# A change to a kernel

A Trainium2 kernel in raw Bass for eight cores. Each change is traced through the code before it is run; then its result is given, and at the end why.

## The inputs

From the reference program:

~~~python
kernel_name = 'mk_macaron_d1_jaxref_r4_ed0a50'
~~~

The reference program's inputs, by name, type and shape, before any split over the cores:

~~~text
L0_attn_x: float32 [8, 1024, 256]
L0_attn_W_Q: float32 [512, 256]
L0_attn_W_K: float32 [512, 256]
L0_attn_W_V: float32 [512, 256]
L0_attn_W_g_w: float32 [512, 256]
L0_attn_W_g_b: float32 [512]
L0_attn_W_O: float32 [256, 512]
L0_attn_decay_log: float32 [8]
L0_ffn_W_r: float32 [256, 256]
L0_ffn_W_k: float32 [256, 256]
L0_ffn_W_v: float32 [256, 256]
L0_ffn_mu_r: float32 [256]
L0_ffn_mu_k: float32 [256]
~~~

## The kernel

This version passes the check below. Parts that the changes do not touch are left out, as marked.

~~~python
from contextlib import ExitStack
import concourse.bass as bass
import concourse.mybir as mybir
import numpy as np
F32 = mybir.dt.float32
F32R = mybir.dt.float32r
ACT = mybir.ActivationFunctionType
ALU = mybir.AluOpType
CORES = 8
P = 128
HALF = P // 2
BLOCKS = 4
MOVED = 6
Z = 2
GT = Z * P
RING = 4
LN_EPS = 1e-5
DEN_EPS = 1e-6
DIRECT = {"k": 2, "r": 0, "v": 2}
PE_ORDER = """
warm:3 warm:11 turn:0 warm:1 ffn_k:0a ffn_k:0b turn:1 ffn_r:0 ffn_v:0a ffn_v:0b turn:2 ffn_k:1 ffn_r:1 ffn_v:1
b_turn:0 turn:3 ffn_k:2 ffn_r:2 q:0 k:0 ffn_k:3 q:1 k:1 ffn_v:2 g:0 ffn_r:3 g:1 b_turn:1 scores:0 v:0 v:1 q:2 k:2 v:2
# ... lines 23 to 28 left out
ACT_ORDER = """
# ... lines 30 to 42 left out
DVE_ORDER = """
# ... lines 44 to 58 left out
"""
POOL_ORDER = """
rstd:0 w_low:fk rstd:1 mix_r_low:0 rstd:2 residual:0b mix_r_low:1 b_rstd:0 rstd:3 mix_r_low:2 w_low:k square_low:2
b_rstd:1 q_decay:0 b_rstd:2 square_low:3 residual:3 q_decay:1 s_decay:1 k_decay:1 b_rstd:3 q_decay:3 k_decay:2
q_decay:4 k_decay:3 s_decay:2 y_low:0 s_decay:3 y_low:1 q_decay:5 y_low:2 rstd:4 s_decay:4 s_decay:5 k_decay:5
s_decay:6 q_decay:7 y_low:3 k_decay:6 y_low:4 rstd:5 y_low:5 mix_k_low:5 y_low:6 rstd:6 y_low:7b mix_r_low:5 rstd:7
mix_k_low:6 mix_k_low:7a mix_k_low:7b residual:4 square_low:7a residual:6 residual:7a
"""
SP_ORDER = """
k_out:0 k_out:1 k_in:0 k_in:1 k_out:2 k_out:3 k_in:2 y_move:0 k_in:3 k_out:4 k_out:5 y_move:1 k_in:4 y_move:2 k_in:5
k_out:6 y_move:3 k_out:7 y_move:4 k_in:6 y_move:5 k_in:7
"""
def steps(order):
    for token in order.split():
        step, n = token.split(":")
        if n[-1] in "ab" and n[:-1].isdigit():
            yield step, (int(n[:-1]), "ab".index(n[-1]))
        else:
            yield step, (int(n) if n.isdigit() else n,)
TILES = [(step, *n) for step, n in steps(PE_ORDER) if step not in ("warm", "scores", "numer")]
def done(n, half=None):
    return 2 * n + (2 if half is None else half + 1)
def split_before(m, j):
    return max(j - DIRECT[m], 0)
def worth(half):
    return 2 if half is None else 1
def earlier(n, half=None):
    return done(n, half) - worth(half)
def parts(half):
    return slice(0, 2) if half is None else slice(half, half + 1)
def build_program(nc, T, D, HD, H):
    DK = HD // H
    KT = D // P
    PT = HD // P
    V1 = DK + 1
    NG = T // GT
    NC = T // P
    assert T % GT == 0 and D == 2 * P and HD == 4 * P and DK == 64 and H == 2 * PT
    wshape = {"fk": (KT, D), "fr": (KT, D), "fv": (KT, D), "q": (KT, HD), "k": (KT, HD), "g": (KT, HD),
              "v": (KT, HD), "o": (PT, D)}
    x_d = nc.dram_tensor("x", [NG, P, Z, D], F32, kind="ExternalInput").ap()
    w_d = {n: nc.dram_tensor(f"w_{n}", [P, k, m], F32, kind="ExternalInput").ap() for n, (k, m) in wshape.items()}
    SMALL = 2 * KT + PT + H + PT
    small_d = nc.dram_tensor("small", [P, SMALL], F32, kind="ExternalInput").ap()
    out_d = nc.dram_tensor("out", [NC, P, D], F32, kind="ExternalOutput").ap()
    yf_d = nc.dram_tensor("yf_d", [NC, PT, P, P], F32, kind="Internal").ap()
    kf_d = nc.dram_tensor("kf_d", [NC, PT, P, P], F32, kind="Internal").ap()
    with ExitStack() as ctx:
        def sb(name, shape, dt=F32):
            return ctx.enter_context(nc.sbuf_tensor(name, shape, dt))
        def pair(name, shape, dt=F32):
            return [sb(f"{name}{i}", shape, dt) for i in range(2)]
        def sem(name):
            return ctx.enter_context(nc.semaphore(name))
        ring = [ctx.enter_context(nc.psum_tensor(f"ring{b}", [P, 512], F32)) for b in range(RING)]
        ps_qk = [ctx.enter_context(nc.psum_tensor(f"ps_qk{e}", [P, PT, P], F32)) for e in range(2)]
        ps_num = ctx.enter_context(nc.psum_tensor("ps_num", [P, 2, 512], F32))
        ident = sb("ident", [P, P])
# ... lines 117 to 130 left out
        dmask = sb("dmask", [P, PT, 2, P])
# ... lines 132 to 134 left out
        X = sb("X", [P, NC, D])
        NLN = 3 * NG
# ... lines 137 to 146 left out
        mixl = {m: pair(f"mixl_{m}", [P, KT, GT], F32R) for m in "kr"}
        ksq = pair("ksq", [P, KT, GT])
        ksh, ksl = pair("ksh", [P, KT, GT], F32R), pair("ksl", [P, KT, GT], F32R)
        fout = pair("fout", [P, Z, D])
        xn_b = sb("xn_b", [P, Z, D])
        xth, xtl = pair("xth", [P, KT, GT], F32R), pair("xtl", [P, KT, GT], F32R)
        ex = {m: sb(f"ex_{m}", [P, 2, GT]) for m in "qk"}
        qk = {m: pair(f"phi_{m}", [P, PT, GT]) for m in "qk"}
        qd = pair("qd", [P, PT, GT])
        gate = pair("gate", [P, PT, GT])
        kd = sb("kd", [P, HD])
        kt = pair("kt", [P, PT, P])
        vv = [sb(f"vv{i}", [P, H, V1]) for i in range(4)]
        at = sb("at", [P, PT, 2, P])
        S = pair("S", [P, PT, V1])
        Sd = sb("Sd", [P, PT, V1])
        den, rden = sb("den", [P, 2, PT]), sb("rden", [P, 2, PT])
        y = sb("y", [P, HD])
        yt = sb("yt", [P, PT, P])
        yg = sb("yg", [P, PT, P])
        yh, yl = pair("yh", [P, PT, P], F32R), pair("yl", [P, PT, P], F32R)
        raw_ = sb("raw_", [P, 3, KT, D])
        raw = {n: raw_[:, i, :, :] for i, n in enumerate(("fk", "fr", "fv"))}
        kf = raw_[:, 0:2, :, :].rearrange("p a k m -> p (a k) m")
        yf = raw_[:, 2, :, :].rearrange("p k m -> p (k m)")
        flat = {"q": qk["q"][1], "k": qk["k"][1], "g": gate[1], "v": qd[1], "o": at, **raw}
        def staged(n):
            t = flat[n]
            f = t[:, :] if len(t.shape) == 2 else t[:, :, :].rearrange("p a b -> p (a b)") if len(t.shape) == 3 else \
                t[:, :, :, :].rearrange("p a b c -> p (a b c)")
            return f.rearrange("p (k m) -> p k m", k=wshape[n][0])
        factor = {n: {"o": 0.5}.get(n, 1.0) for n in wshape}
        s_x = [sem(f"s_x{g}") for g in range(NG)]
# ... lines 180 to 190 left out
        s_relu, s_ks, s_ksh, s_ksl, s_fgate, s_fout, s_res = [
            sem("s_" + n) for n in ("relu", "ks", "ksh", "ksl", "fgate", "fout", "res")]
        s_xth, s_xtl = sem("s_xth"), sem("s_xtl")
        s_neg, s_ex, s_phi = [{m: sem(f"s_{n}_{m}") for m in "qk"} for n in ("neg", "ex", "phi")]
        s_qd, s_gate, s_vv, s_kd, s_qk, s_at, s_num = [
            sem("s_" + n) for n in ("qd", "gate", "vv", "kd", "qk", "at", "num")]
        s_Sd, s_S, s_den, s_rden, s_y, s_yg, s_yh, s_yl, s_bres = [
            sem("s_" + n) for n in ("Sd", "S", "den", "rden", "y", "yg", "yh", "yl", "bres")]
        s_kflip = sem("s_kflip")
        s_kf, s_kt = [[sem(f"s_{n}{c}") for c in range(NC)] for n in ("kf", "kt")]
        s_yflip = sem("s_yflip")
        s_yf, s_yt = [[sem(f"s_{n}{c}") for c in range(NC)] for n in ("yf", "yt")]
        bank_of = {t: (i % RING, i // RING + 1) for i, t in enumerate(TILES)}
        def part_of(step, n, half):
            if half is None:
                return (step, n) if (step, n) in bank_of else (step, n, 1)
            return (step, n, half) if (step, n, half) in bank_of else (step, n)
        def tile(step, n, half=None):
            return ring[bank_of[part_of(step, n, half)][0]]
        def filled(step, n, half=None):
            b, count = bank_of[part_of(step, n, half)]
            return ready[b], count
        def filling(step, n, half=None):
            return ready[bank_of[part_of(step, n, half)][0]], 1
# ... lines 215 to 218 left out
        def emptied(step, n, half=None):
            i = TILES.index(part_of(step, n, half))
            if i < RING:
                return s_ident, 2
            before, *m = TILES[i - RING]
            return last_reader[before], done(*m) if before in halved else m[0] + 1
        act_norms = {key: [n for name, (n, *_) in steps(ACT_ORDER) if name == step] for key, step in (("f", "norm"), ("b", "b_norm"))}
        def group(j):
            g = j % NG
            return g, slice(Z * g, Z * g + Z)
        def of(c):
            return c // Z % 2, slice(c % Z * P, c % Z * P + P)
        def pairs_of(half):
            return slice(2 * parts(half).start, 2 * parts(half).stop)
        block = ctx.enter_context(nc.Block())
        @block.sync
        def _(sp):
            def load_x(g):
                sp.dma_start(X[:, Z * g:Z * g + Z, :], x_d[g]).then_inc(s_x[g], 16)
            def load_w(n):
                sp.dma_start(staged(n), w_d[n]).then_inc(s_w[n], 16)
            for z in range(Z):
                sp.dma_start(X[:, z, :], x_d[0, :, z, :]).then_inc(s_x0[z], 16)
            sp.dma_start(small[:, :], small_d).then_inc(s_small, 16)
            load_w("fk")
            load_w("fr")
            load_x(1)
            load_w("fv")
            load_x(2)
            for n in ("k", "q", "v"):
                load_w(n)
            load_x(3)
            for n in ("g", "o"):
                load_w(n)
            def k_out(i):
                g, z = divmod(i, Z)
                sp.wait_ge(s_kflip, 2 * g + 2)
                sp.dma_start(kf_d[i].rearrange("d p c -> p d c"), kf[:, :, z * P:(z + 1) * P]).then_inc(s_kf[i], 16)
            def woven(t):
                return t.rearrange("d (b j) (m e) -> (j m) (d b) e", b=BLOCKS, m=BLOCKS)
            def k_in(c):
                sp.wait_ge(s_kf[c], 16)
                if c >= 2:
                    sp.wait_ge(s_kd, c - 1)
                sp.dma_start(kt[c % 2][:, :, :].rearrange("p d (b e) -> p (d b) e", b=BLOCKS), woven(kf_d[c])).then_inc(s_kt[c], 16)
            def y_move(c):
                sp.wait_ge(s_yflip, c + 1)
                sp.dma_start(yf_d[c].rearrange("d p c -> p d c"), yf.rearrange("p (d c) -> p d c", d=PT)).then_inc(s_yf[c], 16)
                sp.wait_ge(s_yf[c], 16)
                if c:
                    sp.wait_ge(s_yg, done(c - 1))
                sp.dma_start(yt[:, :, :].rearrange("p d (b e) -> p (d b) e", b=BLOCKS), woven(yf_d[c])).then_inc(s_yt[c], 16)
            for step, n in steps(SP_ORDER):
                {"k_out": k_out, "k_in": k_in, "y_move": y_move}[step](*n)
            for c in range(NC):
                sp.wait_ge(s_res, done(NG + c // Z, c % Z))
                sp.dma_start(out_d[c], X[:, c, :]).then_inc(s_out[c], 16)
            for c in range(NC):
                sp.wait_ge(s_out[c], 16)
        def w_low(eng, n):
            eng.wait_ge(s_wh[n], 1)
            if factor[n] == 1.0:
                eng.tensor_tensor(wl[n][:, :, :], staged(n), wh[n][:, :, :].bitcast(F32), ALU.subtract).then_inc(s_wl[n], 1)
            else:
                eng.scalar_tensor_tensor(wl[n][:, :, :], staged(n), factor[n], wh[n][:, :, :].bitcast(F32),
                                         ALU.mult, ALU.subtract).then_inc(s_wl[n], 1)
        def mix_low(eng, m, j, half=None):
            k = parts(half)
            n = split_before(m, j)
            eng.wait_ge(s_mixh[m], done(n, half))
            if earlier(n, half):
                eng.wait_ge(s_mixl[m], earlier(n, half))
            eng.tensor_tensor(mixl[m][j % 2][:, k, :], mix[m][j % 2][:, k, :], mixh[m][j % 2][:, k, :].bitcast(F32),
                              ALU.subtract).then_inc(s_mixl[m], worth(half))
        def square_low(eng, j, half=None):
            d = parts(half)
            n = split_before("v", j)
            eng.wait_ge(s_ksh, done(n, half))
            if earlier(n, half):
                eng.wait_ge(s_ksl, earlier(n, half))
            eng.tensor_tensor(ksl[j % 2][:, d, :], ksq[j % 2][:, d, :], ksh[j % 2][:, d, :].bitcast(F32),
                              ALU.subtract).then_inc(s_ksl, worth(half))
        def residual(eng, j, half=None):
            g, _ = group(j)
            z = parts(half)
            chunks = slice(Z * g + z.start, Z * g + z.stop)
            eng.wait_ge(s_fout, done(j, half))
            if earlier(j, half):
                eng.wait_ge(s_res, earlier(j, half))
            eng.tensor_tensor(X[:, chunks, :], X[:, chunks, :], fout[j % 2][:, z, :], ALU.add).then_inc(s_res, worth(half))
        def q_decay(eng, i):
            g, d = divmod(i, 2)
# ... lines 311 to 314 left out
                eng.wait_ge(s_qd, i)
            if g == 1:
                eng.wait_ge(s_wl["v"], 1)
            if g >= 2:
                eng.wait_ge(s_num, Z * (g - 1))
            eng.tensor_tensor(qd[g % 2][:, pairs, :].rearrange("p d (z t) -> p d z t", z=Z),
                              qk["q"][g % 2][:, pairs, :].rearrange("p d (z t) -> p d z t", z=Z),
                              power[:, pairs, 1:P + 1].unsqueeze(2).broadcast_to([P, 2, Z, P]), ALU.mult).then_inc(s_qd, 1)
        def y_low(eng, c, half=None):
            d = pairs_of(half)
            eng.wait_ge(s_yh, done(c, half))
            if earlier(c, half):
                eng.wait_ge(s_yl, earlier(c, half))
            eng.tensor_tensor(yl[c % 2][:, d, :], yg[:, d, :], yh[c % 2][:, d, :].bitcast(F32), ALU.subtract).then_inc(s_yl, worth(half))
        def k_decay(eng, c):
            eng.wait_ge(s_kt[c], 16)
            eng.wait_ge(s_mask, 2)
            if c:
                eng.wait_ge(s_kd, c)
            if c:
                eng.wait_ge(*filled("state", c - 1))
            eng.tensor_tensor(kd[:, :].rearrange("p (d e i) -> p d e i", d=PT, e=2),
                              kt[c % 2][:, :, :].rearrange("p d (e i) -> p d e i", e=2),
                              dmask[:, :, :, P - 1:P].to_broadcast((P, PT, 2, DK)), ALU.mult).then_inc(s_kd, 1)
        @block.gpsimd
        def _(pool):
            pool.memset(ident[:, :], 0.0).then_inc(s_ident, 1)
            pool.wait_ge(s_ident, 1)
            pool.affine_select(out=ident[:, :], in_=ident[:, :], compare_op=ALU.not_equal, fill=1.0,
                               base=0, pattern=[[-1, P]], channel_multiplier=1).then_inc(s_ident, 1)
            pool.memset(ln_eps[:, :], LN_EPS).then_inc(s_const, 1)
            pool.memset(m_half[:, :], -0.5).then_inc(s_const, 1)
            pool.memset(m_one[:, :], -1.0).then_inc(s_const, 1)
            pool.memset(xt[:, :, 0:1], 0.0).then_inc(s_const, 1)
            pool.memset(power[:, :, 0:1], 1.0).then_inc(s_const, 1)
            for b in range(2):
                pool.memset(S[b][:, :, :], 0.0).then_inc(s_const, 1)
            for b in range(4):
                pool.memset(vv[b][:, :, DK:V1], 1.0).then_inc(s_const, 1)
            pool.wait_ge(s_const, 11)
            def rstd_of(key, n, at_):
                if n:
                    pool.wait_ge(s_moments[key], n + 1)
                    pool.tensor_tensor(ve[:, at_, :], mv[:, at_, :, 1], ln_eps[:, :], ALU.add).then_inc(s_ve[key], 1)
                pool.wait_ge(s_ve[key], n + 1)
                pool.tensor_tensor(rs[:, at_, :], ve[:, at_, :], m_half[:, :], ALU.pow).then_inc(s_rstd[key], 1)
                if n in act_norms[key]:
                    pool.tensor_tensor(minus[:, at_, :], mv[:, at_, :, 0], m_one[:, :], ALU.mult).then_inc(s_minus[key], 1)
                    pool.wait_ge(s_minus[key], act_norms[key].index(n) + 1)
                    pool.wait_ge(s_rstd[key], n + 1)
                    pool.tensor_tensor(nm[:, at_, :], minus[:, at_, :], rs[:, at_, :], ALU.mult).then_inc(s_nm[key], 1)
            def state_decay(c):
                pool.wait_ge(s_S, c)
                pool.wait_ge(s_power, 1)
                pool.tensor_tensor(Sd[:, :, :], S[c % 2][:, :, :], power[:, :, P:P + 1].to_broadcast((P, PT, V1)),
                                   ALU.mult).then_inc(s_Sd, 1)
            does = {
                "rstd": lambda j: rstd_of("f", j, j), "b_rstd": lambda g: rstd_of("b", g, 2 * NG + g), "s_decay": state_decay,
                "w_low": lambda n: w_low(pool, n), "mix_k_low": lambda j, h=None: mix_low(pool, "k", j, h),
                "mix_r_low": lambda j, h=None: mix_low(pool, "r", j, h), "square_low": lambda j, h=None: square_low(pool, j, h),
                "residual": lambda j, h=None: residual(pool, j, h), "q_decay": lambda i: q_decay(pool, i),
                "y_low": lambda c, h=None: y_low(pool, c, h), "k_decay": lambda c: k_decay(pool, c),
            }
            for step, n in steps(POOL_ORDER):
                does[step](*n)
        @block.scalar
        def _(act):
            def decays(_):
                act.wait_ge(s_small, 16)
                act.activation(gammas[:, :], logits, ACT.Exp, scale=-1.0).then_inc(s_decay, 1)
                act.activation(half_b[:, :], b_gate, ACT.Copy, scale=0.5).then_inc(s_hb, 1)
            def w_high(n):
                act.wait_ge(s_w[n], 16)
                act.activation(wh[n][:, :, :], staged(n), ACT.Copy, scale=factor[n]).then_inc(s_wh[n], 1)
            def norm(key, n, at_, g, xn):
                act.wait_ge(s_nm[key], act_norms[key].index(n) + 1)
                for z in range(Z):
                    last = act.activation(xn[:, z, :], X[:, Z * g + z, :], ACT.Identity, bias=nm[:, at_, z:z + 1], scale=rs[:, at_, z:z + 1])
                last.then_inc(s_norm[key], 2)
            def norm_f(j):
                g, _ = group(j)
                if j:
                    act.wait_ge(s_norm["f"], done(j - 1))
                if j >= 2:
                    act.wait_ge(*filled("turn", j - 2))
                norm("f", j, j, g, xn_f[j % 2])
            def norm_b(g):
                if g:
                    act.wait_ge(s_norm["b"], done(g - 1))
                    act.wait_ge(*filled("b_turn", g - 1))
                norm("b", g, 2 * NG + g, g, xn_b)
            def rests(_=None):
                act.wait_ge(s_small, 16)
                act.activation(rest[:, :], small[:, 0:2 * KT], ACT.Copy, bias=1.0, scale=-1.0).then_inc(s_rest, 1)
            def turned(j, half=None):
                g, _ = group(j)
                k = parts(half)
                act.wait_ge(*filled("turn", j))
                if j >= NG:
                    for m in "kr":
                        act.wait_ge(s_prev[m], done(j - 3))
                act.activation(xt[:, k, 1 + g * GT:1 + (g + 1) * GT], tile("turn", j)[:, :].rearrange("p (k t) -> p k t", k=KT)[:, k, :],
                               ACT.Copy).then_inc(s_turned, worth(half))
            def previous(m, j, half=None):
                g, _ = group(j)
                share = restk if m == "k" else restr
                act.wait_ge(s_turned, done(j, half))
                act.wait_ge(s_rest, 1)
                act.wait_ge(s_const, 11)
                if 2 <= j < 2 + DIRECT[m]:
                    act.wait_ge(*filled("ffn_" + m, j - 2))
                elif j >= 2:
                    act.wait_ge(s_mixl[m], done(split_before(m, j - 2)))
                for k in range(KT)[parts(half)]:
                    last = act.activation(mix[m][j % 2][:, k, :], xt[:, k, g * GT:(g + 1) * GT], ACT.Copy, scale=share[:, k:k + 1])
                last.then_inc(s_prev[m], worth(half))
            def mix_high(m, j, half=None):
                k = parts(half)
                act.wait_ge(s_mix[m], done(j, half))
                if j >= 2 + DIRECT[m]:
                    act.wait_ge(*filled("ffn_" + m, j - 2))
                act.activation(mixh[m][j % 2][:, k, :], mix[m][j % 2][:, k, :], ACT.Copy).then_inc(s_mixh[m], worth(half))
            def relu(j, half=None):
                d = parts(half)
                act.wait_ge(*filled("ffn_k", j, half))
                if 2 <= j < 2 + DIRECT["v"]:
                    act.wait_ge(*filled("ffn_v", j - 2))
                elif j >= 2:
                    act.wait_ge(s_ksl, done(split_before("v", j - 2)))
                act.activation(ksq[j % 2][:, d, :], tile("ffn_k", j, half)[:, :].rearrange("p (d t) -> p d t", d=KT)[:, d, :],
                               ACT.Relu, scale=0.25).then_inc(s_relu, worth(half))
            def square(j, half=None):
                d = parts(half)
                act.wait_ge(s_relu, done(j, half))
                if earlier(j, half):
                    act.wait_ge(s_ks, earlier(j, half))
                act.activation(ksq[j % 2][:, d, :], ksq[j % 2][:, d, :], ACT.Square, scale=2.0).then_inc(s_ks, worth(half))
            def square_high(j, half=None):
                d = parts(half)
                act.wait_ge(s_ks, done(j, half))
                if j >= 2 + DIRECT["v"]:
                    act.wait_ge(*filled("ffn_v", j - 2))
                act.activation(ksh[j % 2][:, d, :], ksq[j % 2][:, d, :], ACT.Copy).then_inc(s_ksh, worth(half))
            def ffn_gate(j):
                act.wait_ge(*filled("ffn_r", j))
                if j >= 2:
                    act.wait_ge(s_res, done(j - 2))
                act.activation(fout[j % 2][:, :, :], tile("ffn_r", j)[:, :].rearrange("p (z d) -> p z d", z=Z), ACT.Tanh,
                               scale=0.5).then_inc(s_fgate, 1)
            def x_high(g):
                act.wait_ge(*filled("b_turn", g))
                if g >= 2:
                    for m in "qkgv":
                        act.wait_ge(*filled(m, 2 * (g - 2) + 1))
                act.activation(xth[g % 2][:, :, :], tile("b_turn", g)[:, :].rearrange("p (k t) -> p k t", k=KT), ACT.Copy).then_inc(s_xth, 1)
            def negative(m, i):
                act.wait_ge(*filled(m, i))
                if i:
                    act.wait_ge(s_phi[m], i)
                act.activation(ex[m][:, :, :], tile(m, i)[:, :].rearrange("p (d t) -> p d t", d=2), ACT.Relu, scale=-1.0).then_inc(s_neg[m], 1)
            def exp(m, i):
                act.wait_ge(s_neg[m], i + 1)
                act.activation(ex[m][:, :, :], ex[m][:, :, :], ACT.Exp, scale=-1.0).then_inc(s_ex[m], 1)
            def gates(i):
                g, h = divmod(i, 2)
                act.wait_ge(*filled("g", i))
                act.wait_ge(s_hb, 1)
                if g == 1:
                    act.wait_ge(s_wl["g"], 1)
                if g >= 2:
                    act.wait_ge(s_yg, done(Z * (g - 1) - 1))
                for dd in range(2):
                    d = 2 * h + dd
                    last = act.activation(gate[g % 2][:, d, :], tile("g", i)[:, dd * GT:(dd + 1) * GT], ACT.Tanh,
                                          bias=half_b[:, d:d + 1], scale=0.5)
                last.then_inc(s_gate, 1)
            def values(c):
                act.wait_ge(*filled("v", c))
                act.wait_ge(s_const, 11)
                if c >= 4:
                    act.wait_ge(s_num, c - 3)
                    act.wait_ge(*filled("state", c - 4))
                act.activation(vv[c % 4][:, :, 0:DK], tile("v", c)[:, :].rearrange("p (h e) -> p h e", h=H), ACT.Copy).then_inc(s_vv, 1)
            def y_high(c, half=None):
                d = pairs_of(half)
                act.wait_ge(s_yg, done(c, half))
                if c >= 2:
                    act.wait_ge(*filled("project", c - 2))
                act.activation(yh[c % 2][:, d, :], yg[:, d, :], ACT.Copy).then_inc(s_yh, worth(half))
            does = {
                "decays": decays, "rests": rests, "w_high": w_high, "turned": turned,
                "prev_k": lambda j, h=None: previous("k", j, h), "prev_r": lambda j, h=None: previous("r", j, h), "mix_k_high": lambda j, h=None: mix_high("k", j, h),
                "mix_r_high": lambda j, h=None: mix_high("r", j, h), "relu": relu, "square": square, "square_high": square_high,
                "norm": norm_f, "b_norm": norm_b, "ffn_gate": ffn_gate,
                "x_high": x_high, "q_neg": lambda i: negative("q", i), "k_neg": lambda i: negative("k", i),
                "q_exp": lambda i: exp("q", i), "k_exp": lambda i: exp("k", i), "gates": gates, "values": values, "y_high": y_high,
            }
            for step, n in steps(ACT_ORDER):
                does[step](*n)
        @block.vector
        def _(dve):
            dve.memset(blank[:, :], 0.0).then_inc(s_blank, 1)
            def decays(_):
                dve.wait_ge(s_decay, 1)
                dve.tensor_scalar(gammas[:, :], gammas[:, :], 1.0, None, ALU.add).then_inc(s_decay, 1)
                dve.wait_ge(s_decay, 2)
                dve.reciprocal(gammas[:, :], gammas[:, :]).then_inc(s_decay, 1)
            def mask(half):
                dve.wait_ge(s_decay, 3)
                dve.wait_ge(s_ident, 2)
                for h in range(half * PT, half * PT + PT):
                    last = dve.tensor_tensor_scan(dmask[:, h // 2, h % 2, :], gam[:, h:h + 1].to_broadcast((P, P)), ident[:, :],
                                                  0.0, ALU.mult, ALU.add)
                last.then_inc(s_mask, 1)
            def powers(_):
                dve.wait_ge(s_decay, 3)
                dve.wait_ge(s_const, 11)
                zeros = S[0][:, :, :].rearrange("p d v -> p (d v)")[:, 0:P]
                for d in range(PT):
                    last = dve.tensor_tensor_scan(power[:, d, 1:P + 1], gamp[:, d:d + 1].to_broadcast((P, P)), zeros,
                                                  1.0, ALU.mult, ALU.add)
                last.then_inc(s_power, 1)
            def stats(j, half=None):
                g, _ = group(j)
                if j == 0:
                    for z in range(Z)[parts(half)]:
                        dve.wait_ge(s_x0[z], 16)
                elif j < NG:
                    dve.wait_ge(s_x[g], 16)
                else:
                    dve.wait_ge(s_bres, Z * g + parts(half).stop)
                stats_of("f", j, g, half)
            def b_stats(g, half=None):
                dve.wait_ge(s_res, done(g, half))
                stats_of("b", 2 * NG + g, g, half)
            def stats_of(key, at_, g, half):
                for z in range(Z)[parts(half)]:
                    last = dve.bn_stats(bn[:, at_, z, :], X[:, Z * g + z, :])
                last.then_inc(s_stats[key], worth(half))
            def moments(key, n, at_):
                dve.wait_ge(s_stats[key], done(n))
                for z in range(Z):
                    last = dve.bn_aggr(mv[:, at_, z, :], bn[:, at_, z, :])
                last.then_inc(s_moments[key], 1)
                if n == 0:
                    dve.wait_ge(s_moments[key], 1)
                    dve.tensor_scalar(ve[:, at_, :], mv[:, at_, :, 1], LN_EPS, None, ALU.add).then_inc(s_ve[key], 1)
            def norm(key, n, at_, g, xn, half=None):
                dve.wait_ge(s_rstd[key], n + 1)
                for z in range(Z)[parts(half)]:
                    last = dve.tensor_scalar(xn[:, z, :], X[:, Z * g + z, :], mv[:, at_, z, 0:1], rs[:, at_, z:z + 1],
                                             ALU.subtract, ALU.mult)
                last.then_inc(s_norm[key], worth(half))
            def norm_f(j, half=None):
                g, _ = group(j)
                if j:
                    dve.wait_ge(s_norm["f"], done(j - 1))
                if j >= 2:
                    dve.wait_ge(*filled("turn", j - 2))
                norm("f", j, j, g, xn_f[j % 2], half)
            def norm_b(g):
                if g:
                    dve.wait_ge(s_norm["b"], done(g - 1))
                    dve.wait_ge(*filled("b_turn", g - 1))
                norm("b", g, 2 * NG + g, g, xn_b)
            def mixing(m, j, half=None):
# ... lines 581 to 585 left out
                for k in range(KT)[parts(half)]:
                    last = dve.scalar_tensor_tensor(mix[m][j % 2][:, k, :], tile("turn", j)[:, k * GT:(k + 1) * GT], mu[:, k:k + 1],
                                                    mix[m][j % 2][:, k, :], ALU.mult, ALU.add)
                last.then_inc(s_mix[m], worth(half))
            def square(j, half=None):
                d = parts(half)
                dve.wait_ge(s_relu, done(j, half))
                if earlier(j, half):
                    dve.wait_ge(s_ks, earlier(j, half))
                dve.tensor_tensor(ksq[j % 2][:, d, :], tile("ffn_k", j, half)[:, :].rearrange("p (d t) -> p d t", d=KT)[:, d, :],
                                  ksq[j % 2][:, d, :], ALU.mult).then_inc(s_ks, worth(half))
            def ffn_out(j, half=None):
                z = parts(half)
                dve.wait_ge(s_fgate, j + 1)
                dve.wait_ge(*filled("ffn_v", j, half))
                f = fout[j % 2][:, z, :]
                dve.scalar_tensor_tensor(f, f, 1.0, tile("ffn_v", j, half)[:, :].rearrange("p (z d) -> p z d", z=Z)[:, z, :],
                                         ALU.add, ALU.mult).then_inc(s_fout, worth(half))
            def x_low(g):
                dve.wait_ge(s_xth, g + 1)
                dve.tensor_tensor(xtl[g % 2][:, :, :], tile("b_turn", g)[:, :].rearrange("p (k t) -> p k t", k=KT),
                                  xth[g % 2][:, :, :].bitcast(F32), ALU.subtract).then_inc(s_xtl, 1)
            def phi(m, i):
                g, d = divmod(i, 2)
# ... lines 610 to 612 left out
                if g >= 2:
                    dve.wait_ge(s_qk, Z * (g - 1))
                    if m == "q":
                        dve.wait_ge(s_qd, i - 3)
                    else:
                        dve.wait_ge(s_kflip, i - 3)
                dve.scalar_tensor_tensor(qk[m][g % 2][:, 2 * d:2 * d + 2, :], tile(m, i)[:, :].rearrange("p (d t) -> p d t", d=2), 1.0,
                                         ex[m][:, :, :], ALU.add, ALU.max).then_inc(s_phi[m], 1)
            def k_flip(i):
                g, h = divmod(i, 2)
                dve.wait_ge(s_phi["k"], i + 1)
                if g:
                    for c in (Z * g - 2, Z * g - 1):
                        dve.wait_ge(s_kf[c], 16)
                else:
                    n = ("fk", "fr")[h]
                    dve.wait_ge(s_wl[n], 1)
                    if DIRECT[n[1]]:
                        dve.wait_ge(*filled("ffn_" + n[1], DIRECT[n[1]] - 1))
                dve.transpose(kf[:, 2 * h:2 * h + 2, :].rearrange("p d (z m j) -> p (d z) m j", z=Z, m=BLOCKS),
                              qk["k"][g % 2][:, 2 * h:2 * h + 2, :].rearrange("p d (z j m) -> p (d z) m j", z=Z, m=BLOCKS)).then_inc(s_kflip, 1)
            def masked(c):
                dve.wait_ge(s_qk, c + 1)
                dve.wait_ge(s_mask, 2)
                if c:
                    dve.wait_ge(s_num, c)
                else:
                    dve.wait_ge(s_wl["o"], 1)
                for e in range(2):
                    last = dve.tensor_tensor(at[:, :, e, :], ps_qk[e][:, :, :], dmask[:, :, e, :], ALU.mult)
                last.then_inc(s_at, 1)
            def s_add(c):
# ... lines 645 to 651 left out
                if c:
                    dve.tensor_tensor(new, Sd[:, :, :], got, ALU.add).then_inc(s_S, 1)
                else:
                    dve.tensor_copy(new, got).then_inc(s_S, 1)
            def outputs(c):
                num = ps_num[:, :, 0:PT * V1].rearrange("p e (d v) -> p e d v", v=V1)
                dve.wait_ge(s_num, c + 1)
                dve.tensor_scalar(den[:, :, :], num[:, :, :, DK], DEN_EPS, None, ALU.add).then_inc(s_den, 1)
                dve.wait_ge(s_den, c + 1)
                dve.reciprocal(rden[:, :, :], den[:, :, :]).then_inc(s_rden, 1)
                dve.wait_ge(s_rden, c + 1)
                if 0 < c <= MOVED:
                    dve.wait_ge(s_yflip, c)
                elif c:
                    dve.wait_ge(*filled("y_turn", c - 1))
                dve.tensor_tensor(y[:, :].rearrange("p (d e v) -> p e d v", d=PT, e=2), num[:, :, :, 0:DK],
                                  rden[:, :, :].unsqueeze(3).broadcast_to([P, 2, PT, DK]), ALU.mult).then_inc(s_y, 1)
            def y_flip(c):
                dve.wait_ge(s_y, c + 1)
                if c:
                    dve.wait_ge(s_yf[c - 1], 16)
                else:
                    dve.wait_ge(s_wl["fv"], 1)
                    if DIRECT["v"]:
                        dve.wait_ge(*filled("ffn_v", DIRECT["v"] - 1))
                dve.transpose(yf[:, :].rearrange("p (d m j) -> p d m j", d=PT, m=BLOCKS),
                              y[:, :].rearrange("p (d j m) -> p d m j", d=PT, m=BLOCKS)).then_inc(s_yflip, 1)
            def gated(c, half=None):
                par, tokens = of(c)
                d = pairs_of(half)
                if c < MOVED:
                    dve.wait_ge(s_yt[c], 16)
                    turned = yt[:, :, :]
                else:
                    dve.wait_ge(*filled("y_turn", c))
                    turned = tile("y_turn", c)[:, :].rearrange("p (d t) -> p d t", d=PT)
                dve.wait_ge(s_gate, 2 * (c // Z) + 2)
                if c:
                    dve.wait_ge(s_yl, done(c - 1))
                dve.scalar_tensor_tensor(yg[:, d, :], gate[par][:, d, tokens], 1.0,
                                         turned[:, d, :],
                                         ALU.add, ALU.mult).then_inc(s_yg, worth(half))
            def b_residual(c):
                dve.wait_ge(*filled("project", c))
                dve.tensor_tensor(X[:, c, :], tile("project", c)[:, 0:D], X[:, c, :], ALU.add).then_inc(s_bres, 1)
            does = {
                "gammas": decays, "mask": mask, "powers": powers, "stats": stats, "b_stats": b_stats,
                "moments": lambda j: moments("f", j, j), "b_moments": lambda g: moments("b", g, 2 * NG + g),
                "norm": norm_f, "b_norm": norm_b, "mix_k": lambda j, h=None: mixing("k", j, h),
                "mix_r": lambda j, h=None: mixing("r", j, h), "square": square, "ffn_out": ffn_out, "x_low": x_low,
                "q_phi": lambda i: phi("q", i), "k_phi": lambda i: phi("k", i), "k_decay": lambda c: k_decay(dve, c), "k_flip": k_flip, "masked": masked,
# ... lines 703 to 711 left out
        def _(pe):
            pe.wait_ge(s_blank, 1)
            def three_passes(w, sums, weights_stay):
                def product(out, data, weight, start=False, stop=False):
                    return pe.matmul(out, *((weight, data) if weights_stay else (data, weight)), start=start, stop=stop)
# ... lines 717 to 734 left out
            def warm(n):
                for _ in range(n):
                    pe.matmul(ps_num[:, 0, 0:P], blank[:, :], blank[:, :], start=True, stop=True)
            def turn(step, n, xn, normed):
                pe.wait_ge(*emptied(step, n))
                for z in range(Z):
                    pe.wait_ge(normed, done(n, z))
                    for k in range(KT):
                        last = pe.transpose(tile(step, n)[:, k * GT + z * P:k * GT + (z + 1) * P], xn[:, z, k * P:(k + 1) * P], ident[:, :])
                last.then_inc(*filling(step, n))
# ... lines 745 to 768 left out
            def direct_by_tokens(step, j, w, data, data_ready, half=None):
                pe.wait_ge(*emptied(step, j, half))
                pe.wait_ge(s_w[w], 16)
                for k in range(KT):
                    pe.wait_ge(data_ready, done(j, k))
                    for z in range(Z)[parts(half)]:
                        last = pe.matmul(tile(step, j, half)[:, z * D:(z + 1) * D], data[:, k, z * P:(z + 1) * P], raw[w][:, k, :],
                                         start=k == 0 and z == parts(half).start, stop=k == KT - 1 and z == parts(half).stop - 1)
                last.then_inc(*filling(step, j, half))
            def project(m, i):
                g, h = divmod(i, 2)
                by_width(m, i, m, 2 * h, (xth[g % 2], xtl[g % 2]), lambda k: (s_xth, g + 1), lambda k: (s_xtl, g + 1))
# ... lines 781 to 790 left out
            def ffn_r(j):
                if j < DIRECT["r"]:
                    direct_by_tokens("ffn_r", j, "fr", mix["r"][j % 2], s_mix["r"])
                    return
                n = split_before("r", j)
                by_tokens("ffn_r", j, "fr", (mixh["r"][j % 2], mixl["r"][j % 2]),
                          lambda k: (s_mixh["r"], done(n, k)), lambda k: (s_mixl["r"], done(n, k)))
            def ffn_v(j, half=None):
                if j < DIRECT["v"]:
                    direct_by_tokens("ffn_v", j, "fv", ksq[j % 2], s_ks, half)
                    return
                n = split_before("v", j)
                by_tokens("ffn_v", j, "fv", (ksh[j % 2], ksl[j % 2]),
                          lambda k: (s_ksh, done(n, k)), lambda k: (s_ksl, done(n, k)), half)
            def project_v(c):
                par, tokens = of(c)
                g = c // Z
                pe.wait_ge(*emptied("v", c))
                three_passes("v", [(tile("v", c)[:, :], [
                    ((xth[par][:, k, tokens], xtl[par][:, k, tokens]), (wh["v"][:, k, :], wl["v"][:, k, :]),
                     (s_xth, g + 1), (s_xtl, g + 1)) for k in range(KT)])], weights_stay=False).then_inc(*filling("v", c))
# ... lines 812 to 829 left out
                def num(d, e):
                    return ps_num[:, e, d * V1:(d + 1) * V1]
# ... lines 832 to 847 left out
            def state(c):
                pe.wait_ge(s_kd, c + 1)
                pe.wait_ge(s_vv, c + 1)
                pe.wait_ge(*emptied("state", c))
                for d in range(PT):
                    for e in range(2):
                        rows = slice(DK * e, DK * e + DK)
                        last = pe.matmul(tile("state", c)[rows, d * V1:(d + 1) * V1], kd[:, d * P + DK * e:d * P + DK * e + DK],
                                         vv[c % 4][:, 2 * d + e, :], start=True, stop=True)
                last.then_inc(*filling("state", c))
            def y_turn(c):
                pe.wait_ge(s_y, c + 1)
                pe.wait_ge(*emptied("y_turn", c))
                for d in range(PT):
                    last = pe.transpose(tile("y_turn", c)[:, d * P:(d + 1) * P], y[:, d * P:(d + 1) * P], ident[:, :])
                last.then_inc(*filling("y_turn", c))
            def project_out(c):
                pe.wait_ge(*emptied("project", c))
                three_passes("o", [(tile("project", c)[:, 0:D], [
                    ((yh[c % 2][:, d, :], yl[c % 2][:, d, :]), (wh["o"][:, d, :], wl["o"][:, d, :]),
                     (s_yh, done(c, d // 2)), (s_yl, done(c, d // 2))) for d in range(PT)])],
                    weights_stay=False).then_inc(*filling("project", c))
            does = {
                "warm": warm, "turn": lambda j: turn("turn", j, xn_f[j % 2], s_norm["f"]), "b_turn": lambda g: turn("b_turn", g, xn_b, s_norm["b"]),
# ... lines 872 to 877 left out
def kernel(L0_attn_x, L0_attn_W_Q, L0_attn_W_K, L0_attn_W_V, L0_attn_W_g_w, L0_attn_W_g_b, L0_attn_W_O, L0_attn_decay_log,
# ... lines 879 to 882 left out
    B, T, D = x.shape
    HD = L0_attn_W_Q.shape[0]
    H = L0_attn_decay_log.shape[0]
    def turned(w):
        w = np.asarray(w).T
        return np.ascontiguousarray(w.reshape(-1, P, w.shape[1]).transpose(1, 0, 2))
    def columns(v):
        return np.asarray(v).reshape(-1, P).T
# ... lines 891 to 904 left out
~~~

## The check

Each version is built for the chip and then run in the instruction-level simulator with its race detector on. The run must end, and the outputs must be finite and agree with the reference within bounds. A version can fail by a data race, a semaphore race, a deadlock, NaN or inf, wrong values, a read of memory that it has not written, or a refusal by the build. The simulator fills memory that was never written with NaN and refuses most reads of bytes that still belong to an earlier tile.

## Change 1, to the kernel above

~~~diff
--- before.py
+++ after.py
@@ -10,6 +10,7 @@
 P = 128
 HALF = P // 2
 BLOCKS = 4
+ROWS = P // BLOCKS
 MOVED = 6
 Z = 2
 GT = Z * P
@@ -65,8 +66,7 @@
 mix_k_low:6 mix_k_low:7a mix_k_low:7b residual:4 square_low:7a residual:6 residual:7a
 """
 SP_ORDER = """
-k_out:0 k_out:1 k_in:0 k_in:1 k_out:2 k_out:3 k_in:2 y_move:0 k_in:3 k_out:4 k_out:5 y_move:1 k_in:4 y_move:2 k_in:5
-k_out:6 y_move:3 k_out:7 y_move:4 k_in:6 y_move:5 k_in:7
+k_move:0 k_move:1 y_move:0 k_move:2 y_move:1 y_move:2 k_move:3 y_move:3 y_move:4 y_move:5
 """
 def steps(order):
     for token in order.split():
@@ -101,8 +101,6 @@
     SMALL = 2 * KT + PT + H + PT
     small_d = nc.dram_tensor("small", [P, SMALL], F32, kind="ExternalInput").ap()
     out_d = nc.dram_tensor("out", [NC, P, D], F32, kind="ExternalOutput").ap()
-    yf_d = nc.dram_tensor("yf_d", [NC, PT, P, P], F32, kind="Internal").ap()
-    kf_d = nc.dram_tensor("kf_d", [NC, PT, P, P], F32, kind="Internal").ap()
     with ExitStack() as ctx:
         def sb(name, shape, dt=F32):
             return ctx.enter_context(nc.sbuf_tensor(name, shape, dt))
@@ -155,19 +153,19 @@
         qd = pair("qd", [P, PT, GT])
         gate = pair("gate", [P, PT, GT])
         kd = sb("kd", [P, HD])
-        kt = pair("kt", [P, PT, P])
+        kt = sb("kt", [P, BLOCKS, Z * P])
         vv = [sb(f"vv{i}", [P, H, V1]) for i in range(4)]
         at = sb("at", [P, PT, 2, P])
         S = pair("S", [P, PT, V1])
         Sd = sb("Sd", [P, PT, V1])
         den, rden = sb("den", [P, 2, PT]), sb("rden", [P, 2, PT])
         y = sb("y", [P, HD])
-        yt = sb("yt", [P, PT, P])
+        yt = sb("yt", [P, BLOCKS, P])
         yg = sb("yg", [P, PT, P])
         yh, yl = pair("yh", [P, PT, P], F32R), pair("yl", [P, PT, P], F32R)
         raw_ = sb("raw_", [P, 3, KT, D])
         raw = {n: raw_[:, i, :, :] for i, n in enumerate(("fk", "fr", "fv"))}
-        kf = raw_[:, 0:2, :, :].rearrange("p a k m -> p (a k) m")
+        kf = raw_[:, 0:2, :, :].rearrange("p a k m -> p (a k m)")
         yf = raw_[:, 2, :, :].rearrange("p k m -> p (k m)")
         flat = {"q": qk["q"][1], "k": qk["k"][1], "g": gate[1], "v": qd[1], "o": at, **raw}
         def staged(n):
@@ -197,9 +195,9 @@
         s_Sd, s_S, s_den, s_rden, s_y, s_yg, s_yh, s_yl, s_bres = [
             sem("s_" + n) for n in ("Sd", "S", "den", "rden", "y", "yg", "yh", "yl", "bres")]
         s_kflip = sem("s_kflip")
-        s_kf, s_kt = [[sem(f"s_{n}{c}") for c in range(NC)] for n in ("kf", "kt")]
+        s_kt = [sem(f"s_kt{g}") for g in range(NG)]
         s_yflip = sem("s_yflip")
-        s_yf, s_yt = [[sem(f"s_{n}{c}") for c in range(NC)] for n in ("yf", "yt")]
+        s_yt = [sem(f"s_yt{c}") for c in range(NC)]
         bank_of = {t: (i % RING, i // RING + 1) for i, t in enumerate(TILES)}
         def part_of(step, n, half):
             if half is None:
@@ -250,26 +248,20 @@
             load_x(3)
             for n in ("g", "o"):
                 load_w(n)
-            def k_out(i):
-                g, z = divmod(i, Z)
+            def k_move(g):
                 sp.wait_ge(s_kflip, 2 * g + 2)
-                sp.dma_start(kf_d[i].rearrange("d p c -> p d c"), kf[:, :, z * P:(z + 1) * P]).then_inc(s_kf[i], 16)
-            def woven(t):
-                return t.rearrange("d (b j) (m e) -> (j m) (d b) e", b=BLOCKS, m=BLOCKS)
-            def k_in(c):
-                sp.wait_ge(s_kf[c], 16)
-                if c >= 2:
-                    sp.wait_ge(s_kd, c - 1)
-                sp.dma_start(kt[c % 2][:, :, :].rearrange("p d (b e) -> p (d b) e", b=BLOCKS), woven(kf_d[c])).then_inc(s_kt[c], 16)
+                if g:
+                    sp.wait_ge(s_kd, Z * g)
+                for b in range(BLOCKS):
+                    sp.dma_start(kt[:, b, :], kf[b * ROWS:(b + 1) * ROWS, :].rearrange("j (m e) -> j m e", m=BLOCKS)).then_inc(s_kt[g], 16)
             def y_move(c):
                 sp.wait_ge(s_yflip, c + 1)
-                sp.dma_start(yf_d[c].rearrange("d p c -> p d c"), yf.rearrange("p (d c) -> p d c", d=PT)).then_inc(s_yf[c], 16)
-                sp.wait_ge(s_yf[c], 16)
                 if c:
                     sp.wait_ge(s_yg, done(c - 1))
-                sp.dma_start(yt[:, :, :].rearrange("p d (b e) -> p (d b) e", b=BLOCKS), woven(yf_d[c])).then_inc(s_yt[c], 16)
+                for n in range(BLOCKS):
+                    sp.dma_start(yt[:, n, :], yf[n * ROWS:(n + 1) * ROWS, :].rearrange("j (m e) -> j m e", m=BLOCKS)).then_inc(s_yt[c], 16)
             for step, n in steps(SP_ORDER):
-                {"k_out": k_out, "k_in": k_in, "y_move": y_move}[step](*n)
+                {"k_move": k_move, "y_move": y_move}[step](*n)
             for c in range(NC):
                 sp.wait_ge(s_res, done(NG + c // Z, c % Z))
                 sp.dma_start(out_d[c], X[:, c, :]).then_inc(s_out[c], 16)
@@ -327,15 +319,15 @@
                 eng.wait_ge(s_yl, earlier(c, half))
             eng.tensor_tensor(yl[c % 2][:, d, :], yg[:, d, :], yh[c % 2][:, d, :].bitcast(F32), ALU.subtract).then_inc(s_yl, worth(half))
         def k_decay(eng, c):
-            eng.wait_ge(s_kt[c], 16)
+            eng.wait_ge(s_kt[c // Z], BLOCKS * 16)
             eng.wait_ge(s_mask, 2)
             if c:
                 eng.wait_ge(s_kd, c)
             if c:
                 eng.wait_ge(*filled("state", c - 1))
-            eng.tensor_tensor(kd[:, :].rearrange("p (d e i) -> p d e i", d=PT, e=2),
-                              kt[c % 2][:, :, :].rearrange("p d (e i) -> p d e i", e=2),
-                              dmask[:, :, :, P - 1:P].to_broadcast((P, PT, 2, DK)), ALU.mult).then_inc(s_kd, 1)
+            of_chunk = kt[:, :, :].rearrange("p (e b) (d z f) -> p z d e b f", e=2, d=PT, z=Z)[:, c % Z]
+            eng.tensor_tensor(kd[:, :].rearrange("p (d e b f) -> p d e b f", d=PT, e=2, b=2), of_chunk,
+                              dmask[:, :, :, P - 1:P].unsqueeze(4).broadcast_to([P, PT, 2, 2, ROWS]), ALU.mult).then_inc(s_kd, 1)
         @block.gpsimd
         def _(pool):
             pool.memset(ident[:, :], 0.0).then_inc(s_ident, 1)
@@ -622,15 +614,14 @@
                 g, h = divmod(i, 2)
                 dve.wait_ge(s_phi["k"], i + 1)
                 if g:
-                    for c in (Z * g - 2, Z * g - 1):
-                        dve.wait_ge(s_kf[c], 16)
+                    dve.wait_ge(s_kt[g - 1], BLOCKS * 16)
                 else:
                     n = ("fk", "fr")[h]
                     dve.wait_ge(s_wl[n], 1)
                     if DIRECT[n[1]]:
                         dve.wait_ge(*filled("ffn_" + n[1], DIRECT[n[1]] - 1))
-                dve.transpose(kf[:, 2 * h:2 * h + 2, :].rearrange("p d (z m j) -> p (d z) m j", z=Z, m=BLOCKS),
-                              qk["k"][g % 2][:, 2 * h:2 * h + 2, :].rearrange("p d (z j m) -> p (d z) m j", z=Z, m=BLOCKS)).then_inc(s_kflip, 1)
+                dve.transpose(kf.rearrange("p (m d c) -> p m d c", m=BLOCKS, d=PT * Z)[:, :, 2 * h * Z:(2 * h + 2) * Z, :],
+                              qk["k"][g % 2][:, 2 * h:2 * h + 2, :].rearrange("p d (z j m) -> p m (d z) j", z=Z, m=BLOCKS)).then_inc(s_kflip, 1)
             def masked(c):
                 dve.wait_ge(s_qk, c + 1)
                 dve.wait_ge(s_mask, 2)
@@ -669,28 +660,29 @@
             def y_flip(c):
                 dve.wait_ge(s_y, c + 1)
                 if c:
-                    dve.wait_ge(s_yf[c - 1], 16)
+                    dve.wait_ge(s_yt[c - 1], BLOCKS * 16)
                 else:
                     dve.wait_ge(s_wl["fv"], 1)
                     if DIRECT["v"]:
                         dve.wait_ge(*filled("ffn_v", DIRECT["v"] - 1))
-                dve.transpose(yf[:, :].rearrange("p (d m j) -> p d m j", d=PT, m=BLOCKS),
-                              y[:, :].rearrange("p (d j m) -> p d m j", d=PT, m=BLOCKS)).then_inc(s_yflip, 1)
+                dve.transpose(yf.rearrange("p (m d t) -> p m d t", m=BLOCKS, d=PT),
+                              y[:, :].rearrange("p (d j m) -> p m d j", d=PT, m=BLOCKS)).then_inc(s_yflip, 1)
             def gated(c, half=None):
                 par, tokens = of(c)
                 d = pairs_of(half)
                 if c < MOVED:
-                    dve.wait_ge(s_yt[c], 16)
-                    turned = yt[:, :, :]
+                    dve.wait_ge(s_yt[c], BLOCKS * 16)
+                    turned = yt[:, :, :].rearrange("p n (d t) -> p d n t", d=PT)[:, d, :, :]
+                    some = gate[par][:, d, tokens].rearrange("p d (n t) -> p d n t", n=BLOCKS)
+                    to = yg[:, d, :].rearrange("p d (n t) -> p d n t", n=BLOCKS)
                 else:
                     dve.wait_ge(*filled("y_turn", c))
-                    turned = tile("y_turn", c)[:, :].rearrange("p (d t) -> p d t", d=PT)
+                    turned = tile("y_turn", c)[:, :].rearrange("p (d t) -> p d t", d=PT)[:, d, :]
+                    some, to = gate[par][:, d, tokens], yg[:, d, :]
                 dve.wait_ge(s_gate, 2 * (c // Z) + 2)
                 if c:
                     dve.wait_ge(s_yl, done(c - 1))
-                dve.scalar_tensor_tensor(yg[:, d, :], gate[par][:, d, tokens], 1.0,
-                                         turned[:, d, :],
-                                         ALU.add, ALU.mult).then_inc(s_yg, worth(half))
+                dve.scalar_tensor_tensor(to, some, 1.0, turned, ALU.add, ALU.mult).then_inc(s_yg, worth(half))
             def b_residual(c):
                 dve.wait_ge(*filled("project", c))
                 dve.tensor_tensor(X[:, c, :], tile("project", c)[:, 0:D], X[:, c, :], ALU.add).then_inc(s_bres, 1)
~~~

### Trace

1. The hunks, in order.
   - `ROWS = 32` is added.
   - `SP_ORDER` becomes ten tokens, with `k_move:0..3` and `y_move:0..5`.
   - The DRAM buffers `yf_d` and `kf_d` go.
   - `kt` becomes one `[128,4,256]` tensor instead of two `[128,4,128]`. `yt` stays 512 wide but is indexed by block. `kf` becomes flat `[128,1024]`.
   - `s_kf` and `s_yf` go. `s_kt` is now per group (4) and `s_yt` per chunk.
   - `k_move` and `y_move` each issue four SBUF-to-SBUF DMAs on one semaphore.
   - `k_decay` waits for 64 and reads a five-dim view.
   - `k_flip` and `y_flip` write new layouts and wait on `s_kt`/`s_yt`.
   - `gated` uses a `[p,d,n,t]` view for moved chunks.

2. Does the K path still give each token its features? `k_flip` takes `"p d (z j m) -> p m (d z) j"`, so a token in its chunk is 4j+m. The 32x32 blocks give `kf[32b+j, m, (d z), f] = k[32b+f, d, z, 4j+m]`. For h=0 the slice is 0:4 of the eight (d z) entries, and for h=1 it is 4:8. The DMA for block b reads rows 32b..32b+31 as `[32,4,256]` and fills `kt[:, b, :]` in order (j,m), so partition 4j+m receives its own token. `of_chunk` splits the block index as (e b), and feature 64e+32b+f lands at `kd` column 128d+64e+32b+f. This is the old layout.

3. The same question for Y. `yf[32n+j, m, d, t] = y[32n+t, d, 4j+m]`, with 4·4·32 = 512 columns. The DMA puts it at `yt[4j+m, n, (d t)]`. `gated` reads `p n (d t) -> p d n t` and pairs it with gate token 32n+t. The values are right, and the `d` slice selects two pairs per half.

4. Are the DMAs legal? The source is `[32,4,256]` and the destination `[128,256]`, with equal element counts (32768) but different ranks. Partitions step only in dim 0 on both sides, which is the Trainium skill's DMA rule, and neither side runs past its row. The slowest dims 32 and 128 both divide by 16, so all 16 engines can be used. Whether the builder demands equal shapes is not printed.

5. Could one of four DMAs satisfy another's wait? Each adds 16 and every consumer waits for `BLOCKS * 16` = 64, which is the whole total of that semaphore. The skill's page on DMA warns that intermediate counts say nothing about which bytes landed; no wait uses one here.

6. `k_decay` operand ranks. The view has four free dims (4,2,2,32).
   - `kd` steps are 128,64,32,1, which collapse to one run.
   - `kt` steps are 64,512,256,1. (e b) collapses to count 4 step 256, leaving three dims.
   - `dmask` steps are 256,128,0,0, of which the first two collapse to count 8 step 128, leaving three dims.

   The Trainium skill's VectorE operand page names a three-pattern layout of 3-D patterns. Each operand alone fits three. A joint collapse does not exist, since (e b) is not mergeable in `dmask` and (b f) is not in `kt`. If the builder folds each operand by itself this is legal, but the printed lines do not show the folding.

7. Other operands. Transpose input steps are m 1, (d z) 128, j 4, which is three free dims. In `gated`, the `yt` view has steps 32,128,1, also three; `some` and `to` collapse to two. Partitions start at 0 throughout.

8. The notable overlap: `kf` spans `fk` (columns 0..511) and `fr` (512..1023). The old `k_flip:0` wrote 0..511 only. The new one writes columns 256m to 256m+127 for m=0..3, so m=2,3 land in `fr`, while its wait names `fk`. Can it overwrite `fr` before its last read? `DIRECT["r"]` is 0, so `fr` is read only by `w_high` and `w_low`, and the split product `ffn_r:0` consumes their results. In `PE_ORDER` `ffn_r:0` precedes `k:0`. By data, group 0's `residual` needs `fout`, which `ffn_gate(0)` fills from `ffn_r:0`; `b_turn:0` and `k:0` come after that. `k_flip:0` waits for `s_phi["k"]` ≥ 1, downstream of all this. The body of `by_tokens` is left out, but `ffn_r` hands it `"fr"`, and a split product without its low weights would not be the passing one.

9. The reverse: `k_flip:1` writes `fk` columns while naming `fr`. `k_flip:0` has already waited for `s_wl["fk"]` and `filled("ffn_k", 1)`, and `s_phi["k"]` ≥ 2 follows the first. The last direct reader of `fk` has finished, provided flip 0 comes first on VectorE, whose order is left out.

10. Reuse of `kt`. `k_move(1)` waits for `s_kd` ≥ 2, so chunks 0 and 1 have been read; `k_move(2)` waits for 4 and `k_move(3)` for 6. `k_decay` chains through `eng.wait_ge(s_kd, c)`, so the counts mean chunks in order although two engines share them. Reuse of `kf` is held by `s_kt[g-1]` ≥ 64 before flips 2g and 2g+1.

11. Reuse of `yt` and `yf`. `y_move(c)` waits for `s_yg` ≥ 2c, all of `gated(c-1)`. `y_flip(c)` waits for `s_yt[c-1]` ≥ 64, after every read of `yf`. The old out-then-in wait on `s_yf` went with the DRAM buffer it guarded.

12. Deadlock. `k_move:1` now stands before `y_move:0` and needs `k_decay:1`, which old `k_in:2` did not (`s_kd` ≥ 1). On Pool `s_decay:1 k_decay:1` precedes `y_low:0`. `k_move:2` needs `k_decay:3`, which Pool also places before `y_low:0`. `k_move:3` needs `k_decay:5`, which follows `y_low:2` but precedes `y_low:3`; `y_move:2` is already earlier on SP. Decays 0 and 4 are absent from Pool, so VectorE runs them. A cycle would arise if VectorE placed `gated:0` or `k_flip:4` ahead of `s_add:0`, or `gated:3` ahead of `k_decay:4` or `s_add:4`. `DVE_ORDER` is left out, so no such placement is shown.

13. Space and stale names. `kt` keeps 4 KiB in all, and the rest is unchanged. Old uses of `s_kf`, `s_yf` and `kf_d` are all replaced in the printed lines. All 256 columns of each `kt` block are written before `k_decay`, since both flips precede `k_move`.

14. Weighing: the layouts, counts and reuse waits close. Open residues are the four-free-dim product of step 6, the unequal DMA ranks of step 4 and the hidden VectorE order of step 12. The riskiest new access is `k_flip:0` writing into `fr`, closed by `dve.wait_ge(s_phi["k"], i + 1)`. A pass is the forecast, with a build refusal as the main alternative.

Verdict before the run: it passes the check (chance of passing: 66 in 100).

### Result

The version was refused by the build.

~~~text
AssertionError: scalar_tensor_tensor: in1 lowers to [[512, 128], [32, 4], [128, 4], [1, 32]], which has 3 free dimensions of more than one element; the compiler back end takes at most two besides the partition dimension (contiguous dimensions merge: slice or rearrange the operand so that they do, or issue one scalar_tensor_tensor per outer index) (the compiler back end: "ScalarTensorTensor instruction requires 2D or 3D inputs")
  line 893, in kernel: build_program(nc, T, D, HD, H)
  line 506, in build_program: @block.vector
  line 702, in _: does[step](*n)
  line 685, in gated: dve.scalar_tensor_tensor(to, some, 1.0, turned, ALU.add, ALU.mult).then_inc(s_yg, worth(half))
~~~

## Trying a fix

The message names `in1` of the `scalar_tensor_tensor` in `gated`. For a whole chunk, the new `yt` view has d (count 4, step 32), n (count 4, step 128) and t (count 32, step 1) after the partition pair `[512, 128]`. The block index n now lies outside d in `yt`: n spans 4 times 32 columns, and one d has only 32, so no two dimensions merge. Step 7 counted these three and accepted them, but this instruction takes two. The set-off is the line `turned = yt[:, :, :].rearrange("p n (d t) -> p d n t", d=PT)[:, d, :, :]`; a half, with d of count 2, has the same slip. A repair that keeps `scalar_tensor_tensor` must supply at most two free dimensions and keep the counts of `s_yg`. One instruction per head pair does so, without touching the DMA layout. The `y_turn` branch merges already.

~~~diff
--- before.py
+++ after.py
@@ -673,15 +673,17 @@
                 if c < MOVED:
                     dve.wait_ge(s_yt[c], BLOCKS * 16)
-                    turned = yt[:, :, :].rearrange("p n (d t) -> p d n t", d=PT)[:, d, :, :]
-                    some = gate[par][:, d, tokens].rearrange("p d (n t) -> p d n t", n=BLOCKS)
-                    to = yg[:, d, :].rearrange("p d (n t) -> p d n t", n=BLOCKS)
+                    products = [(yg[:, i, :].rearrange("p (n t) -> p n t", n=BLOCKS),
+                                 gate[par][:, i, tokens].rearrange("p (n t) -> p n t", n=BLOCKS),
+                                 yt[:, :, i * ROWS:(i + 1) * ROWS]) for i in range(PT)[d]]
                 else:
                     dve.wait_ge(*filled("y_turn", c))
                     turned = tile("y_turn", c)[:, :].rearrange("p (d t) -> p d t", d=PT)[:, d, :]
-                    some, to = gate[par][:, d, tokens], yg[:, d, :]
+                    products = [(yg[:, d, :], gate[par][:, d, tokens], turned)]
                 dve.wait_ge(s_gate, 2 * (c // Z) + 2)
                 if c:
                     dve.wait_ge(s_yl, done(c - 1))
-                dve.scalar_tensor_tensor(to, some, 1.0, turned, ALU.add, ALU.mult).then_inc(s_yg, worth(half))
+                for to, some, turned in products:
+                    last = dve.scalar_tensor_tensor(to, some, 1.0, turned, ALU.add, ALU.mult)
+                last.then_inc(s_yg, worth(half))
             def b_residual(c):
                 dve.wait_ge(*filled("project", c))
~~~

For one pair, `yt` has n of step 128 and t of step 1, two free dimensions, while gate and output merge to one run. Only the last instruction increments `s_yg`, so `done(c)` keeps its counts, and the kernel already signals loops this way. No space is added. The Pool form of `k_decay` is emitted before the vector block and was accepted. What remains is a deadlock in the left-out VectorE order, or a late refusal; a pass is more likely. Chance of passing: 74 in 100.

The patched version deadlocked.

~~~text
DeadlockException: Deadlock detected!
simulate(): machine quiescent with 6 timeline(s) still parked — deadlock:
  Core 0: SP waits for PL, PL waits for DVE, DVE waits for SP.
  Core 0: SP is stuck at I-102 (DMACopy, kernel.py:256): s_kd (Sem192) is 5 and must be >= 6. PL I-294 (TensorTensor, kernel.py:329) would add 1, but comes 4 instructions after I-288, where PL is stuck; 1 more instruction would add to it.
  Core 0: PL is stuck at I-288 (EventSemaphore, just before kernel.py:361): s_S (Sem197) is 4 and must be >= 5. DVE I-1264 (TensorTensor, kernel.py:644) would add 1, but comes 3 instructions after I-1259, where DVE is stuck; 2 more instructions would add to it.
[cut]
~~~

### A second try, on top of the first

The first fault is gone: the version now builds. A deadlock that it hid shows. SP sits in `k_move:3`, whose merged wait asks `s_kd` for 6 and finds 5, so `k_decay:5` is missing. Pool places `s_decay:5` before it, which asks `s_S` for 5 and finds 4, so `s_add:4` is missing. DVE stands three instructions before that add, waiting for SP. Its semaphore is cut; likely it is `s_yt[3]`, as SP has passed `y_move:2` and `k_move:2`, while `y_move:3` is behind `k_move:3`. The fault is the changed `SP_ORDER`. The old order waited for 6 only at `k_in:7`, after `y_move:5`, and issued `y_move:4` before `k_in:6`. The repair must let the Y moves pass first. After `y_move:4` is the place: no later than old `k_in:6`, which fed `k_decay:6`.

~~~diff
--- before.py
+++ after.py
@@ -67,5 +67,5 @@
 """
 SP_ORDER = """
-k_move:0 k_move:1 y_move:0 k_move:2 y_move:1 y_move:2 k_move:3 y_move:3 y_move:4 y_move:5
+k_move:0 k_move:1 y_move:0 k_move:2 y_move:1 y_move:2 y_move:3 y_move:4 k_move:3 y_move:5
 """
 def steps(order):
~~~

`y_move:3` and `y_move:4` can run without `k_move:3`: the old order finished both before loading chunk 6. DVE can then reach `s_add:4`, Pool reaches `k_decay:5`, and `s_kd` becomes 6. `k_move:3` still precedes `y_move:5`, and thus serves `k_decay:6` before `y_low:4` needs to run. Counts and space stay. The remaining risks are a hidden need of `k_decay:5` for `y_move:5` and a race not yet reached; a pass is more likely. Chance of passing: 80 in 100.

The patched version passed the check.

The run confirms the two-dimension `yt` reads and the new SP order; the patched version was not run on a chip. The patch cures the refusal and the deadlock, and gives up the early `k_move:3` and the single product in moved `gated` calls. `s_yt[3]` was a guess at the left-out `DVE_ORDER`. "let the Y moves pass first" is too strong: a need for `y_move:4` is unshown, and directly after `y_move:3` is another place. "finished both": SP had only issued the last load of `y_move:4`.

## Why change 1 failed

The rule comes from the message: the compiler back end allows this instruction two free dimensions besides the partition. Before the change `yt` was dense within each pair, and its two free dimensions merged, so the operand stayed within the limit.

The second rule is about order on one engine. SP runs its list in order, and a wait holds every later token. A move may stand ahead of another only if its own waits can be met without that other. The old list kept this: chunk 6 was loaded by `k_in:6` after two more Y moves, and its wait was for `s_kd` ≥ 5. `k_move(g)` loads two chunks into one `kt`, so it also needs the decay of chunk 5, which sits behind `s_add:4`. Placed ahead of `y_move:3`, it closed a circle, because VectorE waited for SP before reaching that add. The exact VectorE wait is not shown; a wait for `s_yt[3]`, in `gated:3` or `y_flip:4`, fits the printed code. Issuing `y_move:3` first breaks such a circle.

On a chip. The build refuses this version, so no program exists and nothing reaches a chip.

The trace in hindsight. Step 7 counted rightly in "the `yt` view has steps 32,128,1, also three" but judged wrongly. It had the exact shape of the message and let it pass, taking three free dimensions as allowed for every VectorE instruction. It also has `to` collapse to two, while the dense `yg` slice merges to one run. Step 6 supplied that assumption from the skill page's "three 3-D patterns" layout, without asking which opcode uses it or whether the partition is counted. The printed code hinted at the difference: every printed `scalar_tensor_tensor` of the first kernel has operands that collapse to at most two free dimensions, while `tensor_tensor` in `q_decay` takes `"p d (z t) -> p d z t"` with a broadcast. The limit itself is not printed there; the message gives it.

Step 12 came close to the second fault. It compared `k_move:1` with the old order but not `k_move:3`, and named "`gated:3` ahead of `k_decay:4` or `s_add:4`" as a placement that would close a cycle. `y_flip:4`, which step 12 does not list, would wait for the same semaphore as `gated:3`. It then let the left-out `DVE_ORDER` stand as a reason to expect none. The printed old `SP_ORDER` gave a safer test: it issued `y_move:3` and `y_move:4` before `k_in:6`. Step 14 carried the hidden order as a residue but leaves out the operand of step 7, and it names a build refusal as the main alternative and `k_flip:0` writing into `fr` as the riskiest access.

The open questions of steps 4 and 6, unequal DMA ranks and the `k_decay` operands, were settled by the pass: the patched version keeps both as the change wrote them.

To carry over. When a layout change gives a `scalar_tensor_tensor` operand a permuted view, merge its dimensions by hand and require at most two free ones; a limit seen on `tensor_tensor` does not carry over. When several moves are merged into one, give it the strictest of their waits and place it in the queue where that wait can be met without any token that stands behind it.
